# A change to a kernel

A Trainium2 kernel in raw Bass. Each change is traced through the code before it is run; then its result is given, and at the end why.

## The inputs

From the reference program:

~~~python
kernel_name = 'mk_adaln_d1_jaxref_r4_da4f79'
~~~

The reference program's inputs, by name, type and shape:

~~~text
L0_attn_x: float32 [4, 512, 512]
L0_attn_W_qkv: float32 [1536, 512]
L0_attn_b_qkv: float32 [1536]
L0_attn_W_out: float32 [512, 512]
L0_attn_b_out: float32 [512]
L0_ffn_Wg: float32 [8, 512, 512]
L0_ffn_Wu: float32 [8, 512, 512]
L0_ffn_Wd: float32 [8, 512, 512]
L0_ffn_Ga: float32 [2, 512, 64]
L0_ffn_Gb: float32 [2, 64, 512]
L0_ffn_Ua: float32 [2, 512, 64]
L0_ffn_Ub: float32 [2, 64, 512]
L0_ffn_Da: float32 [2, 512, 64]
L0_ffn_Db: float32 [2, 64, 512]
L0_ffn_Wr: float32 [512, 8]
L0_ffn_temperature: float32 [1]
L0_c: float32 [4, 512]
L0_wmod: float32 [512, 3072]
~~~

## The kernel

This version passes the check below. Parts that the changes do not touch are left out, as marked.

~~~python
import concourse.bass as bass
from concourse import mybir
from contextlib import ExitStack
f32 = mybir.dt.float32
f32r = mybir.dt.float32r
bf16 = mybir.dt.bfloat16
ALU = mybir.AluOpType
ACT = mybir.ActivationFunctionType
AX = mybir.AxisListType
ds = bass.ds
P = 128
NB, S, D = 4, 512, 512
H, DK = 16, 32
NC = D // P
NT = S // P
HG = P // DK
NG = H // HG
NE, F, R, NL = 8, 512, 64, 2
NF = F // P
# ... lines 20 to 26 left out
GOLDEN_UPPER = 0.5
FROM_ONE = ("proj_read0", "proj_read1", "h_lo_done", "rope_done", "stk_in0", "stk_in1", "stk_in2", "stk_in3", "mneg_in", "mneg_done", "s_read",
            "p_ready", "pv_ready", "oz_read", "o_lo_done", "x2_stored", "h2_stored", "qk_lo_done",
# ... lines 30 to 36 stand in the diff
        NM = 3
        x_in = norm["x_in"]
        ROWS = (2, 5, 0, 1, 3, 4)
        wmod = sb("wmod_sb", [P, NM, NC, D])
        wraw = sb("wraw", [P, 2, 4 * D])
        cT = sb("cT", [P, NC, NB])
        scT = sb("scT", [P, NC, NB])
# ... lines 44 to 53 stand in the diff
        w_in = [sem(f"w_in{r}") for r in range(2)]
        mod_ready = sem("mod_ready")
        silu_c = sem("silu_c")
        row_read, turned = sem("row_read"), sem("turned")
        gate_pos, gate_mag, gate_row = (sem(n) for n in ("gate_pos", "gate_mag", "gate_row"))
        gate_out = sem("gate_out")
        lora_ready, lora_read = sem("lora_ready"), sem("lora_read")
        delta_out = [sem("delta_out0"), sem("delta_out1")]
        split_hi, split_lo, brow_hi, wr_hi = sem("split_hi"), sem("split_lo"), sem("brow_hi"), sem("wr_hi")
        with nc.Block() as block:
            @block.sync
            def _(sp):
# ... lines 66 to 78 left out
                sp.dma_start(lora_a[:, :, :, :], dram["lora_a"]).then_inc(lora_in, 16)
                sp.dma_start(lora_b[:, :, :, :], dram["lora_b"]).then_inc(lora_in, 16)
                row_in(2)
                chunk_in(0)
                chunk_in(1)
                sp.dma_start(keep["x"][:, :, :], dram["x"][0].rearrange("(t p) d -> p t d", p=P)).then_inc(x_in, 16)
                row_in(3)
# ... lines 86 to 97 stand in the diff
                      .then_inc(delta_out[n % 2], 16)
                for semaphore in one.values():
                    sp.sem_inc(semaphore, 1)
                sp.wait_ge(gate_out, 16)
                sp.wait_ge(tab_in, 16 * 8)
                for half in delta_out:
                    sp.wait_ge(half, 16 * NL * 3 // 2)
# ... lines 105 to 111 left out
                    nc.gpsimd.tensor_tensor(keep["wout_lo"][:, c, :], wraw[:, c % 2, 3 * D:4 * D],
                                            keep["wout_hi"][:, c, :].bitcast(f32), ALU.subtract).then_inc(split_lo, 1)
            @block.tensor
            def _(pe):
                def mod_row(n):
# ... lines 117 to 121 left out
                    elif n == 5:
                        pe.wait_ge(row_read, 1)
                    for kc in range(NC):
                        last = nc.tensor.matmul(ps[0:NB, 5 + n % 3, :], scT[:, kc, :], wmod[:, n % NM, kc, :],
                                                start=(kc == 0), stop=(kc == NC - 1))
                    last.then_inc(mod_ready, 1)
                def mod_turn(n):
                    pe.wait_ge(row_read, n - 1)
                    if n == 2:
# ... lines 131 to 137 stand in the diff
                mod_row(0)
                mod_row(1)
                pe.wait_ge(lora_in, 32)
                for n in range(NL * 3):
# ... lines 142 to 153 left out
            def _(act):
                act.wait_ge(c_in, 16)
                nc.scalar.activation(scT[:, :, :], cT[:, :, :], ACT.Silu).then_inc(silu_c, 1)
                for c in range(NC):
                    act.wait_ge(w_in[c % 2], 16 * (c // 2 + 1))
# ... lines 159 to 165 stand in the diff
                  .then_inc(norm["sd_done"], 1)
            @block.vector
            def _(dve):
                nc.vector.memset(keep["stk"][KHL:KMAX, :, 1, :, :].bitcast(f32), 1.0)
                nc.vector.memset(keep["eps"][:, :], EPS).then_inc(norm["eps_set"], 1)
                nc.vector.memset(keep["ones"][:, :], 1.0)
                nc.vector.memset(keep["ones_row"][:, :].bitcast(f32), 1.0)
                nc.vector.memset(keep["wr_hl"][:, :, :].bitcast(f32), 0.0).then_inc(wr_hi, 1)
                for q in range(2):
# ... lines 175 to 189 stand in the diff
                    if n >= 2:
                        dve.wait_ge(delta_out[n % 2], 16 * (n // 2))
                    for t in range(NF):
                        k = n * NF + t
                        dve.wait_ge(lora_ready, k + 1)
                        if m < 2:
                            dst = delta[:, n % 2, :, t * P:(t + 1) * P]
                            src = ps[:, k % 4, :].rearrange("p (t f) -> p t f", t=NF)
                        else:
                            dst, src = delta[:, n % 2, t, :], ps[:, k % 4, :]
                        nc.vector.tensor_copy(dst, src).then_inc(lora_read, 1)
                    if n < 4:
                        row = n + 2
                        dve.wait_ge(mod_ready, row + 1)
                        if n < 2:
# ... lines 205 to 211 stand in the diff
                            nc.vector.bn_stats(keep["stats"][:, t, :], keep["x"][:, t, :]).then_inc(norm["bn_done"], 1)
                        dve.wait_ge(norm["bn_done"], NT)
                        for t in range(NT):
                            nc.vector.bn_aggr(keep["mv"][:, t, :], keep["stats"][:, t, :]).then_inc(norm["mv_done"], 1)
                nq = NC * NB
                dve.wait_ge(turned, 4)
                for q in range(4):
                    nc.vector.tensor_scalar(keep["modT"][:, q * nq:(q + 1) * nq], ps[:, 4, q * nq:(q + 1) * nq],
# ... lines 220 to 226 stand in the diff
                nc.vector.reciprocal(keep["rstd"][:, :], keep["sd"][:, :]).then_inc(norm["rstd_done"], 1)
                dve.wait_ge(wr_hi, 2)
                nc.vector.tensor_tensor(keep["wr_hl"][:, :, NE:2 * NE], wr, keep["wr_hl"][:, :, 0:NE].bitcast(f32), ALU.subtract)
                dve.wait_ge(norm["rstd_done"], 1)
                for t in range(NT):
                    nc.vector.tensor_scalar(keep["x"][:, t, :], keep["x"][:, t, :], keep["mv"][:, t, 0:1], keep["rstd"][:, t:t + 1],
                                            ALU.subtract, ALU.mult).then_inc(norm["xn_done"], 1)
S_UNITS = [[(3, 0)], [(2, 0), (0, 384)], [(1, 0)]]
ST_UNITS = [[(0, 0)], [(1, 0), (3, 384)], [(2, 0)]]
PCOL = {0: 0, 1: 512, 3: 896, 2: 1024}
PW = 1280
NU = 3 * H
# ... lines 239 to 241 left out
QK = lambda g: ("qk", (2 * g, 2 * g + 1))
MT = lambda g: ("max", (g,))
FOUR = range(NT)
U_FIRST = bank_uses(("norm", FOUR), QK(0), ("v", FOUR), QK(1), MT(0))
# ... lines 246 to 252 stand in the diff
        wqkv_hi, wqkv_lo, wout_hi, wout_lo = (keep[n] for n in ("wqkv_hi", "wqkv_lo", "wout_hi", "wout_lo"))
        stk, modT, lg = keep["stk"], keep["modT"], keep["lg"]
# ... lines 255 to 257 left out
        h_hi = sb("h_hi", [P, NC, S], f32r)
        h_lo = sb("h_lo", [P, NC, S], f32r)
        probs = sb("probs", [P, HG, PW])
        v = sb("v", [P, NT, D])
        o_hi = sb("o_hi", [P, NG, S], f32r)
        o_lo = sb("o_lo", [P, NG, S], f32r)
# ... lines 264 to 273 stand in the diff
        spare = sb("spare", [1, 1])
        mx = sb("mx", [P, HG, NT])
        mneg_hi = sb("mneg_hi", [HG * NT, P], f32r)
        mneg_lo = sb("mneg_lo", [HG * NT, P], f32r)
        ps = ctx.enter_context(nc.psum_tensor("ps_att", [P, 8, 512], f32))
        BS, BST, BP, BO, BZ = 0, 2, 4, 6, 7
        xn2 = probs[:, :, :].rearrange("p a b -> p (a b)")[:, 0:NT * D].rearrange("p (t d) -> p t d", t=NT)
        x_in, ga_in = norm["x_in"], sem("ga_in")
# ... lines 282 to 284 left out
        proj_ready = sem("proj_ready")
        proj_read = [one["proj_read0"], one["proj_read1"]]
        rot_done, sin_done, cos_done, rope_done = sem("rot_done"), sem("sin_done"), sem("cos_done"), one["rope_done"]
        qk_hi_done, qk_lo_done = sem("qk_hi_done"), one["qk_lo_done"]
        stk_in = [one[f"stk_in{j}"] for j in range(HG)]
        s_ready, s_read, st_ready, p_ready = sem("s_ready"), one["s_read"], sem("st_ready"), one["p_ready"]
        mneg_done, mneg_in, pv_ready, oz_read = (one[n] for n in ("mneg_done", "mneg_in", "pv_ready", "oz_read"))
        zinv_done, o_done, o_hi_done, o_lo_done = sem("zinv_done"), sem("o_done"), sem("o_hi_done"), one["o_lo_done"]
        x2_done, x2_stored, h2_stored = sem("x2_done"), one["x2_stored"], one["h2_stored"]
        lg_part, fold_base, fold_done = sem("lg_part"), sem("fold_base"), sem("fold_done")
# ... lines 295 to 302 left out
            def taken(self, eng, *key):
                past(eng, proj_read[self.bank(*key)], len(U_BATCH) // 2 * self.b + (self.base + self.table[key]) // 2 + 1)
            def free(self, eng, *key):
                past(eng, proj_read[self.bank(*key)], len(U_BATCH) // 2 * self.b + (self.base + self.table[key]) // 2)
            def read(self, *key):
                return proj_read[self.bank(*key)]
            def out(self, *key):
                return ps[:, BP + self.bank(*key), :]
        assert len(U_BATCH) % 2 == 0
        first_uses = Uses(U_FIRST, 0, 0)
        uses_of = lambda b, more: Uses(U_BATCH if more else U_LAST, b)
        def norm_number(b, second, more=True):
            return 2 * b + (2 if second and more else 1)
# ... lines 316 to 321 left out
        def carry():
            nc.vector.memset(spare[:, :], 0.0)
        with nc.Block() as block:
            @block.sync
            def _(sp):
# ... lines 327 to 340 left out
                def batch(b, more):
# ... lines 342 to 353 left out
                    if not more:
                        uses.full(sp, "qk", 2 * NG - 1)
                        past(sp, h2_stored, 32 * (NB - 1))
                        for t in range(NB - 1):
# ... lines 358 to 363 stand in the diff
                    if more:
                        n = norm_number(b, True)
                        sp.wait_ge(h_hi_done, NC * n + NC)
                        sp.dma_start(dram["h2"][0, ds(b, 1)].rearrange("o p n -> p (o n)"),
                                     o_hi[:, :, :].bitcast(f32).rearrange("p c s -> p (c s)")).then_inc(h2_stored, 16)
                        past(sp, h_lo_done, NC * n + NC)
                        sp.dma_start(dram["h2"][1, ds(b, 1)].rearrange("o p n -> p (o n)"),
                                     o_lo[:, :, :].bitcast(f32).rearrange("p c s -> p (c s)")).then_inc(h2_stored, 16)
# ... lines 372 to 426 left out
            def _(act):
                def deviation(n):
                    act.wait_ge(mv_done, NT * n + NT)
                    nc.scalar.activation(sd[:, :], mv[:, :, 1], ACT.Sqrt, bias=eps[:, 0:1]).then_inc(sd_done, 1)
# ... lines 431 to 434 left out
                def add_bias(b, r, uses):
                    uses.full(act, "qk", r)
                    m = NG * (r % 2) + r // 2 % NG
                    past(act, qk_lo_done, 2 * NG * b + max(r - 1, 0))
                    nc.scalar.activation(rt[:, r % 2, :], uses.out("qk", r), ACT.Identity,
                                         bias=keep["bias"][:, m:m + 1]).then_inc(uses.read("qk", r), 1)
# ... lines 441 to 457 left out
                def exps(b, g, j):
                    if j == 0:
                        past(act, pv_ready, NG * b + g)
                    for n, unit in enumerate(ST_UNITS):
                        k = NU // NG * g + 3 * j + n
                        act.wait_ge(st_ready, NU * b + k + 1)
                        c0 = PCOL[unit[0][0]]
                        w = sum(S - t * P for t, _ in unit)
                        nc.scalar.activation(probs[:, j, c0:c0 + w], ps[:, BST + k % 2, 0:w], ACT.Exp, scale=SCALE)\
                          .then_inc(p_ready, 1)
                def o_high(b, g):
# ... lines 469 to 471 left out
                    nc.scalar.activation(o_hi[:, g, :], ofull[:, :], ACT.Copy).then_inc(o_hi_done, 1)
                def batch(b, more):
                    uses = uses_of(b, more)
# ... lines 475 to 507 stand in the diff
                    o_high(b, NG - 1)
                    if more:
# ... lines 510 to 524 left out
            def _(dve):
                def statistics(t):
                    nc.vector.bn_stats(stats[:, t, :], x[:, t, :]).then_inc(bn_done, 1)
                def aggregate(n):
                    dve.wait_ge(bn_done, NT * n + NT)
                    carry()
                    for t in range(NT):
                        nc.vector.bn_aggr(mv[:, t, :], stats[:, t, :]).then_inc(mv_done, 1)
                def normalise(n, out):
                    dve.wait_ge(sd_done, n + 1)
                    nc.vector.reciprocal(rstd[:, :], sd[:, :]).then_inc(rstd_done, 1)
                    dve.wait_ge(rstd_done, n + 1)
                    for t in range(NT):
                        nc.vector.tensor_scalar(out[:, t, :], x[:, t, :], mv[:, t, 0:1], rstd[:, t:t + 1],
                                                ALU.subtract, ALU.mult).then_inc(xn_done, 1)
# ... lines 540 to 543 left out
                def first_norm_out(n, b, uses, chunks=FOUR):
                    for c in chunks:
                        uses.full(dve, "norm", c)
                        modulate(n, c, uses.out("norm", c), b, SA, CA, max(c - 1, 0) if uses is first_uses
                                 else NC * n + c - 1).then_inc(uses.read("norm", c), 1)
                def second_norm_out(n, b):
# ... lines 550 to 576 stand in the diff
                                            mneg_hi[:, :].bitcast(f32), ALU.subtract).then_inc(uses.read("max", g), 1)
                def finish(b, g):
                    past(dve, pv_ready, NG * b + g + 1)
                    past(dve, oz_read, NG * b + g)
                    nc.vector.reciprocal(zinv[:, :], ps[:, BZ, :]).then_inc(zinv_done, 1)
                    dve.wait_ge(zinv_done, NG * b + g + 1)
                    past(dve, o_lo_done, NG * b + g)
                    nc.vector.tensor_tensor(ofull[:, :], ps[:, BO, :], zinv[:, :], ALU.mult).then_inc(oz_read, 1)
                    past(dve, oz_read, NG * b + g + 1)
                    nc.vector.tensor_scalar(ofull[:, :], ofull[:, :], keep["bias"][:, 2 * NG + g:2 * NG + g + 1], None,
                                            ALU.add).then_inc(o_done, 1)
                def batch(b, more):
                    uses = uses_of(b, more)
                    for g in range(NG):
                        qk_here = g < 2 or more
                        max_here = g < NG - 1 or more
                        if g == 2 and more:
# ... lines 594 to 621 stand in the diff
                    dve.wait_ge(x_in, 32 * b + (48 if more else 32))
                    for t in range(NT):
# ... lines 624 to 637 left out
                    nc.vector.tensor_copy(lgp[:, :, :], uses.out("lg", 0)[:, 0:NT * 2 * NE].rearrange("p (t e) -> p t e", t=NT))\
                      .then_inc(uses.read("lg", 0), 1)
                    uses.taken(dve, "lg", 0)
                    nc.vector.tensor_tensor(lg[:, ds(b * NT * NE, NT * NE)].rearrange("p (t e) -> p t e", t=NT),
# ... lines 642 to 651 stand in the diff
            def _(pe):
                def transposes(n, xn, uses, chunks=FOUR):
                    pe.wait_ge(xn_done, NT * n + NT)
                    for c in chunks:
                        uses.free(pe, "norm", c)
                        for t in range(NT):
                            last = nc.tensor.transpose(uses.out("norm", c)[:, t * P:(t + 1) * P], xn[:, t, c * P:(c + 1) * P],
                                                       keep["ident"][:, :])
                        last.then_inc(proj_ready, 1)
                def transposes2(n):
                    for t in range(NT):
                        pe.wait_ge(xn_done, NT * n + t + 1)
                        for c in range(NC):
                            last = nc.tensor.transpose(ps[:, c, t * P:(t + 1) * P], xn2[:, t, c * P:(c + 1) * P],
# ... lines 666 to 676 stand in the diff
                    past(pe, h_lo_done, NC * n + c + 1)
                def qk_chunk(r, c, uses, n=None):
                    o = (NG * (r % 2) + r // 2 % NG) * P
                    out = uses.out("qk", r)
                    if c == 0:
                        uses.free(pe, "qk", r)
                    if n is not None:
                        chunk_split(n, c)
                    nc.tensor.matmul(out, wqkv_hi[:, c, o:o + P], h_hi[:, c, :], start=(c == 0), stop=False)
                    nc.tensor.matmul(out, wqkv_hi[:, c, o:o + P], h_lo[:, c, :], start=False, stop=False)
                    last = nc.tensor.matmul(out, wqkv_lo[:, c, o:o + P], h_hi[:, c, :], start=False, stop=(c == NC - 1))
                    if c == NC - 1:
                        last.then_inc(proj_ready, 1)
                def qk_tile(r, uses, n=None):
                    for c in range(NC):
                        qk_chunk(r, c, uses, n)
# ... lines 693 to 727 left out
                def weighted(b, g, bk):
# ... lines 729 to 731 left out
                    for t in range(NT):
                        for j in range(HG):
                            h = HG * g + j
                            lhs = v[:, t, h * DK:(h + 1) * DK] if bk == BO else keep["ones"][:, :]
                            last = nc.tensor.matmul(ps[j * DK:(j + 1) * DK, bk, t * P:S], lhs,
                                                    probs[:, j, PCOL[t]:PCOL[t] + S - t * P],
                                                    start=(t == 0), stop=(t == NT - 1))
                    if bk == BZ:
                        last.then_inc(pv_ready, 1)
                def batch(b, more):
                    uses = uses_of(b, more)
# ... lines 743 to 756 stand in the diff
                            for n in range(3):
                                scores(b, g + 1, HG - 1, n)
                        if g == 1 and more:
                            transposes(norm_number(b, False), x, uses, (0, 1))
# ... lines 761 to 763 left out
                        weighted(b, g, BZ)
                        if g == 1 and more:
# ... lines 766 to 782 stand in the diff
                    for c in range(NC):
                        chunk_split(n, c)
                        for m, part in enumerate(second_norm(more)):
                            last = nc.tensor.matmul(uses.out("lgt", 0), keep["wr_hl"][:, c, :], part[:, c, :],
                                                    start=(c == 0 and m == 0), stop=(c == NC - 1 and m == 1))
                    last.then_inc(proj_ready, 1)
                    uses.taken(pe, "lgt", 0)
                    uses.free(pe, "lg", 0)
                    for t in range(NT):
                        last = nc.tensor.matmul(uses.out("lg", 0)[:, t * 2 * NE:(t + 1) * 2 * NE], lgt[:, t * P:(t + 1) * P],
                                                keep["ident"][0:2 * NE, 0:2 * NE], start=True, stop=True)
                    last.then_inc(proj_ready, 1)
                transposes(0, x, first_uses)
                qk_tile(0, first_uses, 0)
# ... lines 797 to 817 stand in the diff
        mid = sb("mid", [P, 2, S])
        down = sb("down", [P, 2, D])
        gb = sb("gb", [P, NB * D])
        rw = sb("rw", [P, NB * NT, NE])
        ps = ctx.enter_context(nc.psum_tensor("ps_exp", [P, 8, 512], f32))
# ... lines 823 to 831 stand in the diff
        d_ready, d_read, acc_done = one["d_ready"], one["d_read"], one["acc_done"]
        r_act, r_dve, t_in, y_out = sem("r_act"), sem("r_dve"), sem("t_in"), sem("y_out")
        RN = N * NE
        ra, rb, rc, rd, re_, rank = (
            down[:, :, :].rearrange("p a b -> p (a b)")[:, n * RN:(n + 1) * RN] for n in range(6))
        R_Z, R_DIST = 2, 6
        r_sum = sb("r_sum", [P, 4, N])
        temp = sb("temp", [P, 2])
# ... lines 840 to 854 stand in the diff
                for k, (m, t) in enumerate(ORDER):
                    piece_in(1, k, dram["wfold"][(3 + m) * NF + t])
                with sp.Fori(NL, NE) as e:
# ... lines 858 to 903 left out
            def _(act):
                def split_high(e, k):
                    m, t = ORDER[k]
                    r = k % NRAW
                    act.wait_ge(raw_in[r], 16 * (NW // NRAW) * e + 16 * (k // NRAW + 1))
                    nc.scalar.activation(w_hi[:, m, t, :], raw[:, r, :], ACT.Copy).then_inc(w_hi_done, 1)
                def expert(e, more):
# ... lines 911 to 925 left out
                    if more:
                        for k in range(NW):
                            m, t = ORDER[k]
                            if m == 0:
                                act.wait_ge(u_ready, N * e + NF * (NB - 1) + t + 1)
# ... lines 931 to 942 stand in the diff
                expert(NE - 1, False)
            @block.vector
# ... lines 945 to 1022 left out
                    def three(out, parts):
                        for n, (l_hi, l_lo, r_hi, r_lo) in enumerate(parts):
                            nc.tensor.matmul(out, l_hi, r_hi, start=(n == 0), stop=False)
                            nc.tensor.matmul(out, l_hi, r_lo, start=False, stop=False)
                            last = nc.tensor.matmul(out, l_lo, r_hi, start=False, stop=(n == len(parts) - 1))
                        return last
# ... lines 1029 to 1062 left out
def adaln_block(nc, dram, out):
    with ExitStack() as top:
        lg = top.enter_context(nc.sbuf_tensor("lg", [P, NB * NT * NE], f32))
# ... lines 1066 to 1071 stand in the diff
            keep = {"lg": lg, "h2_hi": h2_hi, "h2_lo": h2_lo}
            for part, h2 in (("hi", h2_hi), ("lo", h2_lo)):
                keep["wqkv_" + part] = h2[:, 0:NB - 1].rearrange("p b c s -> p (b c s)").rearrange("p (c n) -> p c n", c=NC)
                keep["wout_" + part] = h2[:, NB - 1]
            for name, shape, dt in (
# ... lines 1077 to 1079 left out
                    ("modT", [P, 4 * NC * NB], f32), ("cos", [P, S], f32), ("sin", [P, S], f32), ("ident", [P, P], f32),
                    ("identb", [P, P], bf16), ("maskS", [P, P], bf16), ("maskT", [P, P], bf16),
                    ("bias", [P, 3 * NG], f32), ("ones", [P, DK], f32), ("ones_row", [1, P], f32r),
# ... lines 1083 to 1091 stand in the diff
    import concourse.bacc as bacc
    from concourse.bass_utils import run_bass_kernel_spmd as run
    a = {k.replace("L0_", ""): np.asarray(v) for k, v in inputs.items()}
# ... lines 1095 to 1123 left out
    data["rank"] = np.tile((NE - np.arange(NE)).astype(np.float32), (P, NB * NT))
    nc = bacc.Bacc("TRN2", target_bir_lowering=False, num_devices=1)
    arrays, dram = {}, {}
# ... lines 1127 to 1129 left out
        dram[name] = nc.dram_tensor("in_" + name, value.shape, mybir.dt.from_np(value.dtype), kind="ExternalInput").ap()
    for name, shape in (("gates", (2, NB, D)), ("delta", (NL * 3 * NF, P, D)), ("x2", (NB, P, NT * D)), ("h2", (2, NB, P, NC * S)),
                        ("wfold", (NL * 3 * NF, P, D))):
        dram[name] = nc.dram_tensor(name + "_scratch", shape, f32, kind="Internal").ap()
# ... lines 1134 to 1137 left out
~~~

## The check

Each version is built for the chip and then run in the instruction-level simulator with its race detector on. The run must end, and the outputs must be finite and agree with the reference within bounds. A version can fail by a data race, a semaphore race, a deadlock, NaN or inf, wrong values, a read of memory that it has not written, or a refusal by the build. The simulator fills memory that was never written with NaN and refuses most reads of bytes that still belong to an earlier tile. The race detector takes semaphore waits and drains, with what follows from them, as order. Queue order serves between TensorE's matmuls and transposes, except in the row-tile case below; on another engine it does not order a compute instruction's write after an earlier compute instruction's read, whatever the distance. It also counts as data races, when nothing orders them, two engines on one PSUM bank and 32-partition quadrant, reads included; two matmuls from different row tiles of one tiling mode into one bank and quadrant; and two Pool instructions in which different Q7 cores both read or both write the same 16 partitions, the cores being counted from each operand's start partition. A wait on an engine's compute instruction covers its earlier compute instructions. Most reads of SBUF or PSUM bytes last written under another tensor's name are refused, padding included.

## Change 1, to the kernel above

~~~diff
--- before.py
+++ after.py
@@ -30,7 +30,7 @@
             "mid_done", "d_ready", "acc_done", "ht_done", "mid_lo_done", "silu_done", "d_read")
 def past(eng, semaphore, n):
     eng.wait_ge(semaphore, n + 1)
-def prepare_block(nc, dram, keep, one, norm):
+def prepare_block(nc, dram, keep, one, norm, raw):
     with ExitStack() as ctx:
         sb = lambda n, s, d=f32: ctx.enter_context(nc.sbuf_tensor(n, s, d))
         sem = lambda n: ctx.enter_context(nc.semaphore(n))
@@ -44,10 +44,9 @@
         lora_a = sb("lora_a", [R, NL, 3, D])
         lora_b = sb("lora_b", [R, NL, 3, D])
         delta = sb("delta", [P, 2, NF, D])
-        mrow = sb("mrow", [NB, 2, D])
-        gpos, gmag = mrow[:, 0], mrow[:, 1]
-        grow = sb("grow", [NB, 2, D])
-        brow = sb("brow", [1, D])
+        mrow = [sb("mrow0", [NB, D])[:, :], raw[0:NB, 3]]
+        gpos, gmag = mrow
+        grow, brow = raw[0:NB, 0:2], raw[0:1, 2]
         ps = ctx.enter_context(nc.psum_tensor("ps_prep", [P, 8, 512], f32))
         c_in, lora_in, tab_in, ident_in = (sem(n) for n in ("c_in", "lora_in", "tab_in", "ident_in"))
         wmod_in = [sem(f"wmod_in{r}") for r in range(NM)]
@@ -86,12 +85,12 @@
                 row_in(4)
                 for name in ("cos", "sin", "identb", "maskS", "maskT", "bias", "wr"):
                     sp.dma_start(keep[name][:, :], dram[name]).then_inc(tab_in, 16)
-                sp.dma_start(brow[:, :], dram["bout"]).then_inc(tab_in, 16)
+                sp.dma_start(brow, dram["bout"]).then_inc(tab_in, 16)
                 chunk_in(2)
                 row_in(5)
                 chunk_in(3)
                 sp.wait_ge(gate_row, 2)
-                sp.dma_start(dram["gates"].rearrange("g b d -> b g d"), grow[:, :, :]).then_inc(gate_out, 16)
+                sp.dma_start(dram["gates"].rearrange("g b d -> b g d"), grow).then_inc(gate_out, 16)
                 for n in range(NL * 3):
                     sp.wait_ge(lora_read, NF * (n + 1))
                     sp.dma_start(dram["delta"][n * NF:(n + 1) * NF].rearrange("t p f -> p t f"), delta[:, n % 2])\
@@ -131,7 +130,7 @@
                         pe.wait_ge(ident_in, 16)
                     for dc in range(NC):
                         o = ((n - 2) * NC + dc) * NB
-                        last = nc.tensor.matmul(ps[:, 4, o:o + NB], mrow[:, n % 2, dc * P:(dc + 1) * P],
+                        last = nc.tensor.matmul(ps[:, 4, o:o + NB], mrow[n % 2][:, dc * P:(dc + 1) * P],
                                                 keep["ident"][0:NB, 0:NB], start=True, stop=True)
                     last.then_inc(turned, 1)
                 pe.wait_ge(silu_c, 1)
@@ -159,7 +158,7 @@
                     nc.scalar.activation(keep["wqkv_hi"][:, c, :], wraw[:, c % 2, 0:3 * D], ACT.Copy).then_inc(split_hi, 1)
                     nc.scalar.activation(keep["wout_hi"][:, c, :], wraw[:, c % 2, 3 * D:4 * D], ACT.Copy).then_inc(split_hi, 1)
                 act.wait_ge(tab_in, 16 * 8)
-                nc.scalar.activation(keep["bout_hi"][:, :], brow[:, :], ACT.Copy).then_inc(brow_hi, 1)
+                nc.scalar.activation(keep["bout_hi"][:, :], brow, ACT.Copy).then_inc(brow_hi, 1)
                 act.wait_ge(norm["mv_done"], NT)
                 act.wait_ge(norm["eps_set"], 1)
                 nc.scalar.activation(keep["sd"][:, :], keep["mv"][:, :, 1], ACT.Sqrt, bias=keep["eps"][:, 0:1])\
@@ -175,15 +174,15 @@
                     dve.wait_ge(mod_ready, 1 + q)
                     if q:
                         dve.wait_ge(gate_row, q)
-                    nc.vector.tensor_scalar(gpos[:, :], ps[0:NB, 5 + q, :], 0.0, 2.0, ALU.is_ge, ALU.mult).then_inc(gate_pos, 1)
-                    nc.vector.tensor_copy(gmag[:, :], ps[0:NB, 5 + q, :]).then_inc(gate_mag, 1)
+                    nc.vector.tensor_scalar(gpos, ps[0:NB, 5 + q, :], 0.0, 2.0, ALU.is_ge, ALU.mult).then_inc(gate_pos, 1)
+                    nc.vector.tensor_copy(gmag, ps[0:NB, 5 + q, :]).then_inc(gate_mag, 1)
                     dve.wait_ge(gate_mag, 3 * q + 1)
-                    nc.vector.scalar_tensor_tensor(gmag[:, :], gmag[:, :], -1.0, gmag[:, :], ALU.mult, ALU.max).then_inc(gate_mag, 1)
+                    nc.vector.scalar_tensor_tensor(gmag, gmag, -1.0, gmag, ALU.mult, ALU.max).then_inc(gate_mag, 1)
                     dve.wait_ge(gate_mag, 3 * q + 2)
-                    nc.vector.tensor_scalar(gmag[:, :], gmag[:, :], 0.25, None, ALU.max).then_inc(gate_mag, 1)
+                    nc.vector.tensor_scalar(gmag, gmag, 0.25, None, ALU.max).then_inc(gate_mag, 1)
                     dve.wait_ge(gate_mag, 3 * q + 3)
                     dve.wait_ge(gate_pos, q + 1)
-                    nc.vector.scalar_tensor_tensor(grow[:, q, :], gpos[:, :], -1.0, gmag[:, :], ALU.add, ALU.mult)\
+                    nc.vector.scalar_tensor_tensor(raw[0:NB, q, :], gpos, -1.0, gmag, ALU.add, ALU.mult)\
                       .then_inc(gate_row, 1)
                 for n in range(NL * 3):
                     e, m = n // 3, n % 3
@@ -205,7 +204,7 @@
                             dve.wait_ge(gate_row, 2)
                         else:
                             dve.wait_ge(turned, n - 1)
-                        nc.vector.tensor_copy(mrow[:, row % 2, :], ps[0:NB, 5 + row % 3, :]).then_inc(row_read, 1)
+                        nc.vector.tensor_copy(mrow[row % 2], ps[0:NB, 5 + row % 3, :]).then_inc(row_read, 1)
                     if n == 2:
                         dve.wait_ge(x_in, 16)
                         for t in range(NT):
@@ -220,7 +219,7 @@
                                             1.0 if q in (CA, CB) else 0.0, None, ALU.add)
                 wr = keep["wr"][:, :].rearrange("p (c e) -> p c e", c=NC)
                 dve.wait_ge(brow_hi, 1)
-                nc.vector.tensor_tensor(keep["bout_lo"][:, :], brow[:, :], keep["bout_hi"][:, :].bitcast(f32), ALU.subtract)
+                nc.vector.tensor_tensor(keep["bout_lo"][:, :], brow, keep["bout_hi"][:, :].bitcast(f32), ALU.subtract)
                 dve.wait_ge(wr_hi, 1)
                 nc.vector.tensor_copy(keep["wr_hl"][:, :, 0:NE], wr).then_inc(wr_hi, 1)
                 dve.wait_ge(norm["sd_done"], 1)
@@ -246,7 +245,9 @@
 U_BATCH = bank_uses(QK(2), MT(1), QK(3), ("norm", (0, 1)), MT(2), ("norm", (2, 3)), QK(4), MT(3), QK(5), MT(4),
                     ("v", FOUR), ("out", FOUR), ("lgt", (0,)), ("lg", (0,)))
 U_LAST = bank_uses(QK(2), MT(1), QK(3), MT(2), MT(3), ("out", FOUR), ("lgt", (0,)), ("lg", (0,)))
-def attend_block(nc, dram, keep, one, norm, h_in):
+ORDER = [(m, t) for t in range(NF) for m in (0, 1)] + [(2, t) for t in range(NF)]
+NRAW = 4
+def attend_block(nc, dram, keep, one, norm, h_in, raw, raw_in):
     with ExitStack() as ctx:
         sb = lambda n, s, d=f32: ctx.enter_context(nc.sbuf_tensor(n, s, d))
         sem = lambda n: ctx.enter_context(nc.semaphore(n))
@@ -264,10 +265,7 @@
         qk = sb("qk", [P, 4, S], f32r)
         ht = sb("ht", [P, 2, S])
         rt = sb("rt", [P, 2, S])
-        rrot = sb("rrot", [P, S])
-        rcos = sb("rcos", [P, S])
-        zinv = sb("zinv", [P, S])
-        ofull = sb("ofull", [P, S])
+        rrot, rcos, zinv, ofull = (raw[:, k] for k in range(4))
         proj = rt
         lgt = sb("lgt", [2 * NE, S])
         lgp = sb("lgp", [P, NT, 2 * NE])
@@ -358,6 +356,13 @@
                             for part, h2 in enumerate((keep["h2_hi"], keep["h2_lo"])):
                                 sp.dma_start(h2[:, t].rearrange("p c s -> p (c s)").bitcast(f32), dram["h2"][part, t])\
                                   .then_inc(h_in[t], 16)
+                        sp.wait_ge(fold_done, 16 * NB // NL)
+                        for k, (m, t) in enumerate(ORDER[:NRAW]):
+                            if k == 0:
+                                past(sp, rope_done, 2 * NG * NB)
+                            elif k == 2:
+                                past(sp, o_lo_done, NG * NB)
+                            sp.dma_start(raw[:, k, :], dram["wfold"][m * NF + t]).then_inc(raw_in[k], 16)
                     sp.wait_ge(x2_done, NT * b + NT)
                     sp.dma_start(dram["x2"][ds(b, 1)].rearrange("o p n -> p (o n)"), x[:, :, :].rearrange("p t d -> p (t d)"))\
                       .then_inc(x2_stored, 16)
@@ -475,33 +480,29 @@
                     next_norm = lambda c: h_high(norm_number(b, False), h_hi, lambda c: uses.taken(act, "norm", c), (c, c + 1))
                     for g in range(NG):
                         qk_here = g < 2 or more
-                        if g == 1 and more:
-                            deviation(norm_number(b, False))
-                        late = g == 2
                         exps(b, g, 0)
-                        if late and more:
+                        if g == 2 and more:
                             next_norm(2)
-                        if qk_here and not late:
+                        exps(b, g, 1)
+                        if qk_here and g != 2:
                             add_bias(b, 2 * g + 4, uses)
-                        exps(b, g, 1)
-                        if qk_here and not late:
-                            add_bias(b, 2 * g + 5, uses)
                         if g:
                             o_high(b, g - 1)
-                        if qk_here and late:
-                            add_bias(b, 2 * g + 4, uses)
                         exps(b, g, 2)
-                        if qk_here and late:
-                            add_bias(b, 2 * g + 5, uses)
                         if qk_here:
+                            add_bias(b, 2 * g + (4 if g == 2 else 5), uses)
                             qk_high(b, 2 * g + 4)
                         exps(b, g, 3)
+                        if qk_here and g == 2:
+                            add_bias(b, 2 * g + 5, uses)
                         if qk_here:
                             qk_high(b, 2 * g + 5)
                         if g == 1 and more:
                             next_norm(0)
                         if g < NG - 1 or more:
                             max_high(b, g + 1, uses)
+                        if g == 0 and more:
+                            deviation(norm_number(b, False))
                     if more:
                         values(uses, 0)
                         values(uses, 1)
@@ -550,27 +551,29 @@
                     for c in range(NC):
                         dve.wait_ge(lnt_ready, NC * b + c + 1)
                         modulate(n, c, ps[:, c, :], b, SB, CB, NC * n + c - 1).then_inc(ht_done, 1)
-                def rotate(b, r, uses):
-                    past(dve, rope_done, 2 * NG * b + r)
-                    uses.taken(dve, "qk", r)
-                    carry()
-                    nc.vector.stream_shuffle(rrot[:, :], rt[:, r % 2, :], [(i + DK // 2) % DK for i in range(DK)])\
-                      .then_inc(rot_done, 1)
-                    dve.wait_ge(rot_done, 2 * NG * b + r + 1)
-                    nc.vector.tensor_tensor(rrot[:, :], rrot[:, :], keep["sin"][:, :], ALU.mult).then_inc(sin_done, 1)
-                    dve.wait_ge(sin_done, 2 * NG * b + r + 1)
-                    dve.wait_ge(cos_done, 2 * NG * b + r + 1)
-                    nc.vector.tensor_tensor(rt[:, r % 2, :], rrot[:, :], rcos[:, :], ALU.add).then_inc(rope_done, 1)
-                def maxima(b, g, j):
-                    if j == 0:
+                def rotate(b, r, uses, part):
+                    if part == 0:
+                        past(dve, rope_done, 2 * NG * b + r)
+                        uses.taken(dve, "qk", r)
+                        carry()
+                        nc.vector.stream_shuffle(rrot[:, :], rt[:, r % 2, :], [(i + DK // 2) % DK for i in range(DK)])\
+                          .then_inc(rot_done, 1)
+                    elif part == 1:
+                        dve.wait_ge(rot_done, 2 * NG * b + r + 1)
+                        nc.vector.tensor_tensor(rrot[:, :], rrot[:, :], keep["sin"][:, :], ALU.mult).then_inc(sin_done, 1)
+                    else:
+                        dve.wait_ge(sin_done, 2 * NG * b + r + 1)
+                        dve.wait_ge(cos_done, 2 * NG * b + r + 1)
+                        nc.vector.tensor_tensor(rt[:, r % 2, :], rrot[:, :], rcos[:, :], ALU.add).then_inc(rope_done, 1)
+                def maxima(b, g, j, n):
+                    if j == 0 and n == 0:
                         past(dve, mneg_done, NG * b + g)
-                    for n, unit in enumerate(S_UNITS):
-                        k = NU // NG * g + 3 * j + n
-                        dve.wait_ge(s_ready, NU * b + k + 1)
-                        for t, c0 in unit:
-                            last = nc.vector.tensor_reduce(mx[:, j, t:t + 1], ps[:, BS + k % 2, c0:c0 + (t + 1) * P],
-                                                           AX.X, ALU.max, negate=True)
-                        last.then_inc(s_read, 1)
+                    k = NU // NG * g + 3 * j + n
+                    dve.wait_ge(s_ready, NU * b + k + 1)
+                    for t, c0 in S_UNITS[n]:
+                        last = nc.vector.tensor_reduce(mx[:, j, t:t + 1], ps[:, BS + k % 2, c0:c0 + (t + 1) * P],
+                                                       AX.X, ALU.max, negate=True)
+                    last.then_inc(s_read, 1)
                 def max_low(b, g, uses):
                     past(dve, mneg_done, NG * b + g + 1)
                     nc.vector.tensor_tensor(mneg_lo[:, :], uses.out("max", g)[0:HG * NT, 0:P],
@@ -594,28 +597,25 @@
                             first_norm_out(norm_number(b, False), b + 1, uses, (2, 3))
                         if g:
                             finish(b, g - 1)
+                        for j in range(HG):
+                            turn = 2 * g + 3 + j
+                            for n in range(3):
+                                if qk_here and j in (1, 2):
+                                    rotate(b, turn, uses, n)
+                                if max_here:
+                                    maxima(b, g + 1, j, n)
+                            if g == 0 and more:
+                                if j == 0:
+                                    dve.wait_ge(x_in, 32 * b + 32)
+                                statistics(j)
+                            elif g == 1 and more and j == 2:
+                                normalise(norm_number(b, False), x)
+                        if g == 1 and more:
+                            first_norm_out(norm_number(b, False), b + 1, uses, (0, 1))
+                        if g == 0 and more:
+                            aggregate(norm_number(b, False))
                         if max_here:
-                            maxima(b, g + 1, 0)
-                        if qk_here:
-                            rotate(b, 2 * g + 4, uses)
-                        if max_here:
-                            maxima(b, g + 1, 1)
-                        if qk_here:
-                            rotate(b, 2 * g + 5, uses)
-                        if max_here:
-                            maxima(b, g + 1, 2)
-                        if g == 1 and more:
-                            normalise(norm_number(b, False), x)
-                        if max_here:
-                            maxima(b, g + 1, 3)
-                            if g == 1 and more:
-                                first_norm_out(norm_number(b, False), b + 1, uses, (0, 1))
                             max_low(b, g + 1, uses)
-                        if g == 0 and more:
-                            dve.wait_ge(x_in, 32 * b + 32)
-                            for t in range(NT):
-                                statistics(t)
-                            aggregate(norm_number(b, False))
                     finish(b, NG - 1)
                     past(dve, qk_lo_done, 2 * NG * b + (12 if more else 8))
                     dve.wait_ge(ga_in, 16 * b + 16)
@@ -642,10 +642,14 @@
                                             lgp[:, :, 0:NE], lgp[:, :, NE:2 * NE], ALU.add).then_inc(lg_part, 1)
                     dve.wait_ge(lg_part, b + 1)
                 first_norm_out(0, 0, first_uses)
-                for r in range(4):
-                    rotate(0, r, first_uses)
+                for r in range(3):
+                    for part in range(3):
+                        rotate(0, r, first_uses, part)
                 for j in range(HG):
-                    maxima(0, 0, j)
+                    for n in range(3):
+                        if j == 1:
+                            rotate(0, 3, first_uses, n)
+                        maxima(0, 0, j, n)
                 max_low(0, 0, first_uses)
                 each_batch(dve, batch)
             @block.tensor
@@ -666,11 +670,11 @@
                                                        keep["ident"][:, :])
                             if t == NT - 1:
                                 last.then_inc(lnt_ready, 1)
-                def three(out, parts, close=True):
+                def three(out, parts):
                     for n, (l_hi, l_lo, r_hi, r_lo) in enumerate(parts):
                         nc.tensor.matmul(out, l_hi, r_hi, start=(n == 0), stop=False)
                         nc.tensor.matmul(out, l_hi, r_lo, start=False, stop=False)
-                        last = nc.tensor.matmul(out, l_lo, r_hi, start=False, stop=(close and n == len(parts) - 1))
+                        last = nc.tensor.matmul(out, l_lo, r_hi, start=False, stop=(n == len(parts) - 1))
                     return last
                 def chunk_split(n, c):
                     pe.wait_ge(h_hi_done, NC * n + c + 1)
@@ -743,14 +747,13 @@
                     for g in range(NG):
                         qk_here = g < 2 or more
                         max_here = g < NG - 1 or more
-                        late = 1 if g == 2 else 0
-                        CHUNKS = ((0, 1), (2,), (3,))
+                        late = 3 if g == 2 else 0
                         for j in range(HG):
                             for n in range(3):
                                 scores_t(b, g, j, n)
-                                if qk_here and j - late in (0, 1):
-                                    for c in CHUNKS[n]:
-                                        qk_chunk(2 * g + 4 + j - late, c, uses, norm_number(b, False) if g == 2 and j == late else None)
+                                c = 3 * j + n - late
+                                if qk_here and 0 <= c < 2 * NC:
+                                    qk_chunk(2 * g + 4 + c // NC, c % NC, uses, norm_number(b, False) if g == 2 and c < NC else None)
                                 if max_here and j:
                                     scores(b, g + 1, j - 1, n)
                         if max_here:
@@ -766,17 +769,29 @@
                             transposes(norm_number(b, False), x, uses, (2, 3))
                     if more:
                         values(uses)
+                    def project(t, groups):
+                        tok = slice(t * P, (t + 1) * P)
+                        out = uses.out("out", t)
+                        for g in groups:
+                            nc.tensor.matmul(out, o_hi[:, g, tok], wout_hi[:, g, :], start=(g == 0), stop=False)
+                            nc.tensor.matmul(out, o_hi[:, g, tok], wout_lo[:, g, :], start=False, stop=False)
+                            nc.tensor.matmul(out, o_lo[:, g, tok], wout_hi[:, g, :], start=False, stop=False)
+                            if g == NG - 1:
+                                nc.tensor.matmul(out, keep["ones_row"][:, :], keep["bout_hi"][:, :], start=False, stop=False)
+                                nc.tensor.matmul(out, keep["ones_row"][:, :], keep["bout_lo"][:, :], start=False, stop=True)\
+                                  .then_inc(proj_ready, 1)
+                    pe.wait_ge(o_hi_done, NG * b + NG - 1)
+                    past(pe, o_lo_done, NG * b + NG - 1)
+                    for t in (0, 1):
+                        uses.free(pe, "out", t)
+                        project(t, range(NG - 1))
                     pe.wait_ge(o_hi_done, NG * b + NG)
                     past(pe, o_lo_done, NG * b + NG)
-                    for t in range(NT):
-                        tok = slice(t * P, (t + 1) * P)
+                    for t in (0, 1):
+                        project(t, (NG - 1,))
+                    for t in (2, 3):
                         uses.free(pe, "out", t)
-                        out = uses.out("out", t)
-                        three(out, [(o_hi[:, g, tok], o_lo[:, g, tok], wout_hi[:, g, :], wout_lo[:, g, :]) for g in range(NG)],
-                              close=False)
-                        nc.tensor.matmul(out, keep["ones_row"][:, :], keep["bout_hi"][:, :], start=False, stop=False)
-                        nc.tensor.matmul(out, keep["ones_row"][:, :], keep["bout_lo"][:, :], start=False, stop=True)\
-                          .then_inc(proj_ready, 1)
+                        project(t, range(NG))
                     n = norm_number(b, True, more)
                     transposes2(n)
                     uses.free(pe, "lgt", 0)
@@ -797,21 +812,20 @@
                 qk_tile(1, first_uses)
                 values(first_uses)
                 qk_tile(2, first_uses)
-                qk_tile(3, first_uses)
                 for j in range(HG):
                     for n in range(3):
                         scores(0, 0, j, n)
+                        if 3 * j + n < NC:
+                            qk_chunk(3, 3 * j + n, first_uses)
                 max_transpose(0, 0, first_uses)
                 each_batch(pe, batch)
-def experts_block(nc, dram, lg, h_hi, h_lo, one, h_in, out):
+def experts_block(nc, dram, lg, h_hi, h_lo, one, h_in, raw, raw_in, out):
     with ExitStack() as ctx:
         sb = lambda n, s, d=f32: ctx.enter_context(nc.sbuf_tensor(n, s, d))
         sem = lambda n: ctx.enter_context(nc.semaphore(n))
         acc = sb("acc", [P, NB * NT, D])
         w_hi = sb("w_hi", [P, 3, NF, D], f32r)
         w_lo = sb("w_lo", [P, 3, NF, D], f32r)
-        NRAW = 4
-        raw = sb("raw", [P, NRAW, D])
         mid_hi = sb("mid_hi", [P, 2, NF, S], f32r)
         mid_lo = sb("mid_lo", [P, 2, NF, S], f32r)
         sg = sb("sg", [P, 2, S])
@@ -823,9 +837,7 @@
         BG, BU, BD = 0, 2, 4
         N = NB * NT
         NW = 3 * NF
-        ORDER = [(m, t) for t in range(NF) for m in (0, 1)] + [(2, t) for t in range(NF)]
         x2_in, gb_in = sem("x2_in"), sem("gb_in")
-        raw_in = [sem(f"raw_in{k}") for k in range(NRAW)]
         w_hi_done, w_lo_done = sem("w_hi_done"), sem("w_lo_done")
         g_ready, u_ready, silu_done, mid_done = sem("g_ready"), sem("u_ready"), one["silu_done"], one["mid_done"]
         mid_hi_done, mid_lo_done = sem("mid_hi_done"), one["mid_lo_done"]
@@ -840,15 +852,16 @@
         with nc.Block() as block:
             @block.sync
             def _(sp):
-                def piece_in(e, k, src, first=False):
-                    if not first:
-                        sp.wait_ge(w_hi_done, NW * e + k - NRAW + 1)
-                        sp.wait_ge(w_lo_done, NW * e + k - NRAW + 1)
+                def piece_in(e, k, src):
+                    sp.wait_ge(w_hi_done, NW * e + k - NRAW + 1)
+                    sp.wait_ge(w_lo_done, NW * e + k - NRAW + 1)
                     sp.dma_start(raw[:, k % NRAW, :], src).then_inc(raw_in[k % NRAW], 16)
-                sp.dma_start(temp[:, 0:1], dram["temperature"]).then_inc(t_in, 16)
-                sp.dma_start(rank[:, :], dram["rank"]).then_inc(t_in, 16)
                 for k, (m, t) in enumerate(ORDER):
-                    piece_in(0, k, dram["wfold"][m * NF + t], first=k < NRAW)
+                    if k == NRAW:
+                        sp.dma_start(temp[:, 0:1], dram["temperature"]).then_inc(t_in, 16)
+                        sp.dma_start(rank[:, :], dram["rank"]).then_inc(t_in, 16)
+                    if k >= NRAW:
+                        piece_in(0, k, dram["wfold"][m * NF + t])
                 sp.dma_start(gb[:, :], dram["gates"][1].rearrange("b d -> (b d)").partition_broadcast(P)).then_inc(gb_in, 16)
                 for t in range(NB):
                     sp.dma_start(acc[:, t * NT:(t + 1) * NT, :].rearrange("p t d -> p (t d)"), dram["x2"][t]).then_inc(x2_in, 16)
@@ -931,12 +944,14 @@
                             elif m == 2 and t == 0:
                                 past(act, d_ready, N * (e + 1))
                             split_high(e + 1, k)
+                for k in range(NRAW):
+                    split_high(0, k)
                 act.wait_ge(r_dve, R_Z)
                 nc.scalar.activation(ra[:, :], ra[:, :], ACT.Exp, scale=-1.0).then_inc(r_act, 1)
                 act.wait_ge(r_dve, R_DIST)
                 nc.scalar.activation(rb[:, :], rd[:, :], ACT.Exp, scale=-1.0 / 0.1).then_inc(r_act, 1)
                 nc.scalar.activation(rc[:, :], rd[:, :], ACT.Exp, scale=-1.0 / 0.3).then_inc(r_act, 1)
-                for k in range(NW):
+                for k in range(NRAW, NW):
                     split_high(0, k)
                 with act.Fori(0, NE - 1) as e:
                     expert(e, True)
@@ -1066,6 +1081,8 @@
         one = {n: top.enter_context(nc.semaphore(n)) for n in FROM_ONE}
         h2_hi, h2_lo = (top.enter_context(nc.sbuf_tensor(n, [P, NB, NC, S], f32r)) for n in ("h2_hi", "h2_lo"))
         h_in = [top.enter_context(nc.semaphore(f"h_in{t}")) for t in range(NB - 1)]
+        raw = top.enter_context(nc.sbuf_tensor("raw", [P, NRAW, D], f32))
+        raw_in = [top.enter_context(nc.semaphore(f"raw_in{k}")) for k in range(NRAW)]
         norm = {n: top.enter_context(nc.semaphore(n))
                 for n in ("x_in", "eps_set", "bn_done", "mv_done", "sd_done", "rstd_done", "xn_done")}
         with ExitStack() as ctx:
@@ -1083,9 +1100,9 @@
                     ("bout_hi", [1, D], f32r), ("bout_lo", [1, D], f32r),
                     ("wr", [P, NC * NE], f32), ("wr_hl", [P, NC, P], f32r)):
                 keep[name] = ctx.enter_context(nc.sbuf_tensor(name, shape, dt))
-            prepare_block(nc, dram, keep, one, norm)
-            attend_block(nc, dram, keep, one, norm, h_in)
-        experts_block(nc, dram, lg, h2_hi, h2_lo, one, h_in, out)
+            prepare_block(nc, dram, keep, one, norm, raw)
+            attend_block(nc, dram, keep, one, norm, h_in, raw, raw_in)
+        experts_block(nc, dram, lg, h2_hi, h2_lo, one, h_in, raw, raw_in, out)
 def kernel(**inputs):
     import numpy as np
     import ml_dtypes
~~~

### Trace

1. The hunks, in the diff's order.
   - `prepare_block` takes `raw`. `mrow[1]` becomes `raw[0:NB, 3]`, `grow` becomes `raw[0:NB, 0:2]`, `brow` becomes `raw[0:1, 2]`, and `mrow0` stays separate. The uses are rewritten.
   - `ORDER` and `NRAW` become globals. `rrot, rcos, zinv, ofull` become `raw[:, 0..3]`.
   - SP in the last batch prefetches four pieces into `raw`, behind `fold_done`, `rope_done` and `o_lo_done`.
   - ACT: `add_bias`, `o_high` and `deviation` are reordered.
   - DVE: `rotate` is cut into three parts and `maxima` into units, which are interleaved. Statistics and aggregate move earlier.
   - PE: qk chunks go one per unit, the output projection is split for t = 0, 1, and first tile 3 is interleaved with scores.
   - Experts: `raw` and `raw_in` come from outside, SP skips pieces 0..3, and ACT splits four pieces first.

2. Space and names. Prepare loses `mrow` 4096 + `grow` 4096 + `brow` 2048 bytes and gains `raw` 8192 + `mrow0` 2048, net 0. Attend loses 4 x 2048 and gains 8192. Experts only moves its 8192. All views carry the name `raw`, so no byte is read under a name other than its writer's. `NF` is defined above `ORDER`.

3. Prepare operands. `gpos` is `mrow0` and `gmag` is `raw[0:4, 3]`; both start at partition 0, as does `raw[0:NB, q, :]`, so no two-input VectorE instruction spans quadrants. Can row 2 or row 3 overwrite the gate scratch too early? For n = 0, 1 DVE waits `gate_row` 2 first; for rows 4 and 5 it waits `turned` n-1, that is 1 and 2. Slots 0 and 1 are read by the gates DMA, and SP waits `gate_out` 16 before leaving. Slot 2 is written by the `bout` DMA; ACT reads it after `tab_in` 16*8, and DVE after `brow_hi`, which follows that wait. The slots are disjoint. Every reader lies in the prepare block, before attend writes them.

4. Last-batch prefetch. Is `past(sp, rope_done, 2 * NG * NB)` reachable and complete? Rotations: 4 at first, 8 in each of three batches (r = 4..11), and 4 in the last (r = 4..7): 4 + 24 + 4 = 32 = 2*4*4. The last `rope_done` instruction is the last reader of `rrot` and `rcos`, so slots 0 and 1 are free. `o_lo_done` gets 4 per batch, 16 in all, equal to `NG * NB`. The `o_lo` writer needs `o_hi` and `ofull`, so it follows `o_high`, which follows `o_done`, which follows the last `zinv` read. Slots 2 and 3 are free. The exact `o_lo` lines are left out.

5. Which folds are needed? `ORDER[:4]` is (0,0),(1,0),(0,1),(1,1), rows 0, 4, 1, 5 of `wfold`. `16 * NB // NL` = 32. The lines that increment `fold_done` are left out, so it cannot be read here whether later fold DMAs may fill that count. The Trainium skill's DMA page warns that DMAs sharing a semaphore may do so when in flight together. This stays a residual risk.

6. Can SP block itself there? The `x2_done` wait that follows needs the projection, which needs `o_lo` 16 anyway. The batch's stk, mneg, x and gate loads are not printed; nothing printed after the prefetch feeds `o_lo`. No cycle is visible.

7. PE chunks. For g = 0, 1, 3, c = 3j+n: r = 2g+4 ends at unit (1,0) and r = 2g+5 at (2,1). For g = 2, `late` 3 shifts them to (2,0) and (3,1). All eight run once. `chunk_split` is called for c < 4 at g = 2 only, covering norm chunks 0..3; ACT issues `next_norm(2)` after `exps(b, 2, 0)`, ahead of the need.

8. Cycle test at g = 2, the tightest case. DVE `rotate(8)` part 0 waits for `add_bias(8)`, which ACT does after `exps` j = 2. PE issues `scores_t` (2,2) before `scores(3,1,2)`, the first score that needs `s_read` of unit (1,0). So the exps finish, `add_bias(8)` runs, and DVE goes on. `qk_high(8)` needs rotation part 2, which follows maxima (1,0) and (1,1); their scores are issued at PE (2,0) and (2,1). `add_bias(9)` follows `exps` j = 3; `scores_t` (3,2) precedes `scores(3,2,2)`, which needs `s_read` (2,0). `scores(3,2,1)` before it needs only (1,2). No cycle. For other g, `add_bias(2g+4)` follows exps j = 1 and `add_bias(2g+5)` follows j = 2, with more slack.

9. Projection banks. In `U_BATCH`, qk 8 and 9 are uses 10 and 11, freed by norm 2 and 3, which DVE reads at the start of g = 2. MT(3) is 12, freed by qk 8. No free wait depends on a later `add_bias`.

10. Rotate hazards. Part 0 waits `rope_done` r before overwriting `rrot`; part 1 waits `rot_done`; part 2 waits `sin_done` and `cos_done`. The maxima in between write `mx` only. `mx` is guarded at j = 0, n = 0 by `mneg_done`, and later units belong to the same group.

11. Statistics. At g = 0, tile j is read after `x_in` 32b+32, waited at j = 0. The old `stats` are safe because DVE had waited `sd_done`, which follows `mv_done`. `aggregate` waits `bn_done` and precedes `max_low`; ACT does `max_high(b, 1)` and then `deviation`, which needs `mv_done`. DVE reaches aggregate without anything from `max_high`, so no loop forms. `normalise` at g = 1, j = 2 waits `sd_done`, given at the end of ACT's g = 0. The x load's position on SP is left out: were it behind a transfer that needs g = 0's rotations, the earlier wait would hang. No printed line shows this.

12. First group. PE runs `scores(0,0,...)` with chunks of tile 3 after units 0..3. Unit 2 needs `s_read` 1, which DVE gives after rotations 0..2, and these need tiles 0..2 only. `add_bias(3)` needs `qk_lo_done` for r = 0, 1, so ACT has already passed `qk_high(0)` and `qk_high(1)`. Tile 3's slot is use 11, freed by v use 9. DVE takes rotation 3 at j = 1, unit by unit. Closed.

13. Projection. t = 0 and 1 are consecutive uses and so alternate banks; the two open accumulations never share a bank, and `first_mm` of one clears only its own bank, as the Trainium skill's PSUM page states. Groups 0..2 wait o_hi and o_lo at 4b+3; group 3 waits 4b+4. Group 3 adds with `start=False`, then the bias closes. `free` for out 2 follows project 0's completion and its reader. ACT's visible `o_high(b, NG - 1)` depends on PE work issued before the projection, so waiting for v reads makes no cycle.

14. Experts. `raw_in[k]` has 16 from attend; `split_high(0, k)` for k < 4 waits 16*(0+1). Piece 4 waits `w_hi_done` and `w_lo_done` of 1, then makes 32 on slot 0. Per expert 12/4 = 3 loads, matching `NW // NRAW`. The temperature and rank loads come before piece 4's wait, so routing cannot be starved by it. `w_hi` is written in the same order k = 0..11.

15. Weighing. The riskiest new access is the prefetch DMA into `raw[:, 0:4]` over the attention scratch; it is closed by `past(sp, rope_done, 2 * NG * NB)` and `past(sp, o_lo_done, NG * NB)`, whose counts agree. What remains rests on unprinted `fold_done` and x-load lines. The forecast is a pass.

Verdict before the run: it passes the check (chance of passing: 80 in 100).

### Result

The version failed with a semaphore race.

~~~text
SemaphoreRace: SP (I-621) waits for semaphore $180 fold_done >= 32, which can be met by Pool (I-674) (incremented it to 16), Pool (I-674) (incremented it to 32) and also by Pool (I-674) (incremented it to 48), Pool (I-824) (incremented it to 64): on hardware the wait may pass after either.
~~~

## Trying a fix

Step 5 left this open: SP (I-621) waits `fold_done` for `16 * NB // NL` = 32, while Pool's I-674 to 48 and I-824 to 64 are ordered after neither the wait nor the counted increments. Counting all 16 * NB = 64 leaves no increment uncounted.

~~~diff
--- before.py
+++ after.py
@@ -357,5 +357,5 @@
                                 sp.dma_start(h2[:, t].rearrange("p c s -> p (c s)").bitcast(f32), dram["h2"][part, t])\
                                   .then_inc(h_in[t], 16)
-                        sp.wait_ge(fold_done, 16 * NB // NL)
+                        sp.wait_ge(fold_done, 16 * NB)
                         for k, (m, t) in enumerate(ORDER[:NRAW]):
                             if k == 0:
~~~

The message lists four increments, ending at 64, so a wait for 64 counts them all. The new risk is a deadlock, if Pool's last fold needs something SP issues after the prefetch. The printed code there holds only the x2 store in the last batch, and `o_lo_done` already demands the attention be finished. The left-out Pool lines and a second hidden fault remain risks; a pass is likely. Chance of passing: 80 in 100.

The patched version passed the check.

The run confirms that a wait for all four increments, in the simulator and not on a chip, ends the race without a deadlock. It cures the fault. It orders more than is likely needed: the loads of pieces 0 to 3 now also wait for the last two folds, which these pieces likely do not need. A separate semaphore for the first two folds would avoid that extra wait, but the Pool lines it needs are not printed.

## Why change 1 failed

For a wait for at least a count of equal steps, none of them known to the waiter before, an increment left out of the count is safe only when it is ordered after the wait or after the increments that were counted. The rule is the checker's. The Trainium skill's DMA page gives the reason if these are DMA completions, as steps of 16 suggest.

Before the change, SP loaded these pieces in the experts block, after the attention block had ended.

If the first two folds write the four pieces, as the halved count suggests, a chip could be harmed only if part or all of a later fold's count arrived before one of those two had landed; SP could then load stale `wfold` rows into `raw`. The issuing Pool lines are not printed, so whether they can be in flight together is unclear.

The trace in hindsight. Step 5 named the very risk, that "later fold DMAs may fill that count", but left it as "a residual risk", and step 15 forecast a pass.

The printed expression spoke against that. `16 * NB // NL` is half of `16 * NB`, and SP waits on it in the last batch, when the later folds may still be arriving. A wait for half of a total built from `NB` steps of 16 needs something to order the other half after the wait or after the first half. Step 5 looked for no such order, and the printed SP lines of the hunk hold none: the `rope_done` and `o_lo_done` waits come after it and order other semaphores. The fold's own increments are not printed, so a total of 64 was a likely reading rather than a proof; the suspicion still deserved more weight than a pass at 80 allows.

Step 4's totals, 32 for `rope_done` and 16 for `o_lo_done`, hold, and the patched version keeps both waits.

To carry over. When a change adds a wait for part of a semaphore's total, find what orders the remaining increments after that wait or after the increments that it counts; where the increments are DMA completions, wait for the full total, or show that the later ones are issued only after the wait or after the counted ones have landed.
